# A change to a kernel

A Trainium2 kernel in raw Bass. Each change is traced through the code before it is run; then its result is given, and at the end why.

## The inputs

From the reference program:

~~~python
kernel_name = 'mk_adaln_d1_jaxref_r4_6c6e47'
_drawn_inputs = setup_inputs
def setup_inputs(seed: int=0):
    np.random.seed(seed)
    _w = jnp.asarray
    def _L0_attn_setup():
        import jax, jax.numpy as jnp
        import numpy as np
        D_MODEL = 256
        N_HEADS = 16
        HEAD_DIM = D_MODEL // N_HEADS
        NEG_INF = jnp.float32(-1e+30)
        def _alibi_causal_mask(S, dtype):
            q = jnp.arange(S)[:, None]
            k = jnp.arange(S)[None, :]
            return jnp.where(k <= q, -(q - k).astype(dtype), NEG_INF)
        key = jax.random.key(seed)
        ks = jax.random.split(key, 5)
        B, S, D = (4, 512, D_MODEL)
        scale = 1.0 / np.sqrt(D)
        x = jax.random.normal(ks[0], (B, S, D), dtype=jnp.float32)
        w_qkv = jax.random.normal(ks[1], (3 * D, D), dtype=jnp.float32) * scale
        b_qkv = jnp.zeros((3 * D,), dtype=jnp.float32)
        w_out = jax.random.normal(ks[2], (D, D), dtype=jnp.float32) * scale
        b_out = jnp.zeros((D,), dtype=jnp.float32)
        return {'x': x, 'w_qkv': w_qkv, 'b_qkv': b_qkv, 'w_out': w_out, 'b_out': b_out}
    _L0_attn_in = _L0_attn_setup()
    def _L0_ffn_setup():
        import jax, jax.numpy as jnp
        import numpy as np
        TOP_P = 0.3
        key = jax.random.key(seed)
        k1, k2, k3, k4 = jax.random.split(key, 4)
        B, S, D, H, E = (4, 1024, 256, 256, 8)
        x = jax.random.normal(k1, (B, S, D), dtype=jnp.float32)
        gate_W = jax.random.normal(k2, (E, D), dtype=jnp.float32) / np.float32(np.sqrt(D))
        expert_W = jax.random.normal(k3, (E, H, D), dtype=jnp.float32) / np.float32(np.sqrt(D))
        out_W = jax.random.normal(k4, (D, H), dtype=jnp.float32) / np.float32(np.sqrt(H))
        return {'x': x, 'gate_W': gate_W, 'expert_W': expert_W, 'out_W': out_W}
    _L0_ffn_in = _L0_ffn_setup()
    _L0_c = _w((lambda *s: np.random.randn(*s).astype(np.float32) * 0.05)(32, 256))
    _L0_wmod = _w((lambda *s: np.random.randn(*s).astype(np.float32) * 0.05)(256, 6 * 256) * 256 ** (-0.5))
    _d = {'L0_attn_x': _L0_attn_in['x'], 'L0_attn_w_qkv': _L0_attn_in['w_qkv'], 'L0_attn_b_qkv': _L0_attn_in['b_qkv'], 'L0_attn_w_out': _L0_attn_in['w_out'], 'L0_attn_b_out': _L0_attn_in['b_out'], 'L0_ffn_gate_W': _L0_ffn_in['gate_W'], 'L0_ffn_expert_W': _L0_ffn_in['expert_W'], 'L0_ffn_out_W': _L0_ffn_in['out_W'], 'L0_c': _L0_c, 'L0_wmod': _L0_wmod}
    _x0 = _d['L0_attn_x']
    _d['L0_attn_x'] = jax.random.normal(jax.random.fold_in(jax.random.key(seed), 1), (32, 512, 256), dtype=_x0.dtype)
    del _x0
    return _d
def setup_inputs(seed=0):
    import zlib
    import numpy as np
    out = dict(_drawn_inputs(seed))
    spreads = {'L0_attn_b_qkv': (0.0, 0.294), 'L0_attn_b_out': (0.0, 0.32)}
    factors = {}
    for name, (base, spread) in spreads.items():
        noise = np.random.default_rng([zlib.crc32(name.encode()), seed]).standard_normal(out[name].shape)
        drawn = base * np.exp(spread * noise) if base else spread * noise
        out[name] = jnp.asarray(drawn.astype(out[name].dtype))
    for name, factor in factors.items():
        out[name] = (out[name] * factor).astype(out[name].dtype)
    return out
~~~

## The kernel

This version passes the check below. Parts that the changes do not touch are left out, as marked.

~~~python
from contextlib import ExitStack
import numpy as np
import concourse.bass as bass
from concourse import mybir
F32 = mybir.dt.float32
F16 = mybir.dt.float16
BF16 = mybir.dt.bfloat16
ALU = mybir.AluOpType
ACT = mybir.ActivationFunctionType
AX = mybir.AxisListType
P = 128
WS = 16.0
FS = 4 * WS * WS
QONE = 64.0
EPS = 1e-5
# ... lines 16 to 24 stand in the diff
    6: [(0, "mt", 2, 0), (2, "gate", 0, -2)],
    7: [(0, "pv", 0, 0), (3, "qk", 2, 1), (3, "moe", 0, -2)],
    8: [(3, "mt", 3, 0)],
    9: [(0, "qk", 3, 1), (3, "moe", 1, -2)],
    10: [],
    11: [(0, "pv", 1, 0), (3, "moe", 2, -2)],
    12: [],
    13: [(0, "moe", 3, -2)],
# ... lines 33 to 39 stand in the diff
ACT_AT = {
    0: [(2, "hf_a", 0, 1)],
    1: [(0, "hh_a", 0, 1), (2, "negm", 1, 0), (2, "hf_a", 1, 1)],
    2: [(1, "hh_a", 1, 1), (2, "ou", 3, -1)],
    4: [(0, "qk_hi", 0, 1), (0, "qk_hi", 1, 1), (1, "hf_c", 0, -2), (1, "hh_c", 0, -2), (2, "hf_c", 1, -2),
# ... lines 45 to 55 left out
}
DVE_AT = {
    0: [(0, "rmax", 1, 0), (0, "ot", 0, -2), (3, "bn_c", 0, -2), (3, "ot", 1, -2)],
# ... lines 59 to 84 stand in the diff
    2: [(0, "load_z", 0, 1), (0, "load_o", 0, 1)],
    3: [(0, "load_c", 0, 2), (0, "store_rz", 0, 1)],
}
PE_END = {**PE_AT, 11: [(0, "pv", 1, 0)], 12: [(3, "out", 0, -1)], 13: [(3, "out", 1, -1)], 14: [], 15: [(3, "pv", 2, 0)]}
# ... lines 89 to 95 left out
LATE = {("gate", 0): GAIN, ("moe", 2): ROWS}
PE_SILU_T, PE_MOD_A, PE_QKV, PE_MOD_B, PE_TURNED, PE_LATE = 1, 2, 2, 6, 7, 7
HALF = 64
PARTS = 48
MX_ROWS = 49
# ... lines 101 to 107 stand in the diff
    QT = S // P
    DC = D // P
    E = gate_w.shape[0]
    HP = H // 2
    assert (S, D, QT, DC) == (512, 256, 4, 2) and E == 8
    ctx = ExitStack()
    with ctx:
        def sb(name, shape, dt):
            return ctx.enter_context(nc.sbuf_tensor(name, shape, dt))
        def sem(name):
            return ctx.enter_context(nc.semaphore(name))
        def dram(name, shape, dt):
            return nc.dram_tensor(name, shape, dt, kind="Internal").ap()
        ps = ctx.enter_context(nc.psum_tensor("ps", [P, 8, 512], F32))
        ST, MX, MISC = 0, 3, 6
        ident = sb("ident", [P, P], F32)
# ... lines 124 to 134 left out
        modT = sb("modT", [P, NB, 8], F32)
# ... lines 136 to 142 left out
        negm = sb("negm", [16, P], F16)
        xa = sb("xa", [P, QT, D], F32)
        xn_a = sb("xn_a", [P, QT, D], F32)
# ... lines 146 to 153 stand in the diff
        qk_st = sb("qk_st", [P, 2, 2, S], F16)
        ou = sb("ou", [P, 4, S], F32)
        oc = sb("oc", [P, DC, S], F32)
        zc = sb("zc", [64, P], F32)
        zr = sb("zr", [64, P], F32)
        rz = sb("rz", [P, DC, S], F32)
        om = sb("om", [P, DC, S], F32)
        oh = sb("oh", [P, DC, S], F16)
        ol = sb("ol", [P, DC, S], F16)
        xc = sb("xc", [P, QT, D], F32)
        xg = sb("xg", [P, QT, D], F32)
        ga_bc = sb("ga_bc", [P, 2, D], F32)
        gb_bc = sb("gb_bc", [P, D], F32)
# ... lines 167 to 172 stand in the diff
        xn_c = sb("xn_c", [P, QT, D], F32)
        st_c = sb("st_c", [P, QT, 6], F32)
        mv_c = sb("mv_c", [P, QT, 2], F32)
        ve_c = sb("ve_c", [P, QT], F32)
        nm_c = sb("nm_c", [P, QT], F32)
# ... lines 178 to 181 left out
        hl_c = sb("hl_c", [P, DC, S], F16)
# ... lines 183 to 193 left out
        zs = sb("zs", [P, QT, D], F32)
        zg = sb("zg", [P, QT, D], F32)
        res = sb("res", [P, QT, D], F32)
        neg_half = sb("neg_half", [P, QT], F32)
# ... lines 198 to 222 left out
        bo_bc, g_sgn = rows_of(xn_c, NB, 128, D), rows_of(xn_c, NB, 384, 2 * D)
        g_abs = rows_of(hf_c, NB, 0, 2 * D)
        wo_p = oc[:, 0, :].rearrange("p (k d) -> p k d", k=DC)
        wo_f = zs[:, 2:4, :]
        m_nat = om[:].rearrange("p a b -> p (a b)")[:, 0:4 * P + 4 * HALF]
        ow_t = zs[:, 0:2, :]
# ... lines 229 to 234 stand in the diff
        def sm(name):
            if name not in s:
# ... lines 237 to 244 stand in the diff
                     "aug_loaded", "st_ready", "exp_done", "pv_done", "ou_ready", "ou_stored",
                     "zc_loaded", "oc_loaded", "zr_ready", "rz_stored", "rz_loaded", "om_ready", "oh_ready",
                     "ol_ready", "out_ready", "ot_ready", "x1_ready", "xc_loaded", "ga_loaded", "xg_ready",
                     "lnc_stats", "lnc_aggr", "lnc_ready", "rsc_ready", "xnc_ready", "gb_loaded",
                     "t2_ready", "hfc_ready", "hhc_ready", "hlc_ready", "gate_ready", "gate_step", "gate_exp",
                     "scl_ready", "sel_loaded", "zb_ready", "zg_last", "res_last", "last_rows", "moe_ready", "z0_ready", "zs_ready", "zg_ready", "res_ready", "res_stored"):
            sm(name)
# ... lines 252 to 258 stand in the diff
        PRE = NB - 2
        TAIL = {("out", 0, PRE): (3, "mx_read", NB * 48), ("out", 1, PRE): (4, "mx_read", NB * 48),
                ("moe", 2, PRE - 1): (5, "mx_read", NB * 48), ("moe", 3, PRE - 1): (2, "exp_done", NB * 48),
                ("t2", 0, PRE): (3, "ot_ready", PRE * 2 + 1), ("t2", 1, PRE): (4, "ot_ready", PRE * 2 + 2),
                ("gate", 0, PRE): (5, "zs_ready", PRE * 4 - 1), ("out", 0, LAST): (6, "ou_ready", LAST * 4 + 3),
                ("out", 1, LAST): (7, "ou_ready", LAST * 4 + 4), ("moe", 0, PRE): (2, "zs_ready", PRE * 4),
# ... lines 265 to 269 left out
        def bank_of(name, n, b):
            return TAIL[name, n, b][0] if (name, n, b) in TAIL else MISC + BANK[name, n]
        def live(b):
            return 0 <= b < NB
        def iterations(eng, one, drain=None, end=0):
            for i in range(-2, NB + end if drain else NB + 2):
# ... lines 276 to 282 stand in the diff
                    if at == place and live(i + off) and not (name in early and i + off == 0):
                        steps[name](i + off, n)
# ... lines 285 to 288 left out
        SIDE = [(t, name, n, off) for t in range(SLOTS) for at, name, n, off in sorted(PE_AT.get(t, []), key=lambda x: x[0])]
        def before(name, n, b):
            at = [k for k, x in enumerate(SIDE) if x[1:3] == (name, n)][0]
            i = b - SIDE[at][3]
            for back in range(1, 3 * len(SIDE)):
                laps, k = divmod(at - back, len(SIDE))
                _, other, m, off = SIDE[k]
# ... lines 296 to 313 left out
        def _(sp):
            def ld(name, dst, src, **kw):
                sp.dma_start(dst, src, **kw).then_inc(s[name], 16)
# ... lines 317 to 322 stand in the diff
            ld("ld_q", b_raw, b_qkv[0:2 * D].rearrange("(c p) -> p c", p=P), allow_slow_non_contiguous=True)
            ld("ld_q", m_nat, mask_d)
            ld("ld_w", wm_nat[:, :, 3 * D:5 * D], wm[:, :, 3 * D:5 * D])
            ld("ld_w", wo_nat, w_out.rearrange("(k p) d -> p k d", p=P))
            ld("ld_w", ow_nat, out_w.rearrange("(k p) d -> p k d", p=P))
# ... lines 328 to 334 left out
            for n, part in enumerate((2, 5)):
                ld("ld_x", wg_nat[:, :, n, :], wm[:, :, part * D:(part + 1) * D])
# ... lines 337 to 344 stand in the diff
                for g in (n // 2 * 2, n // 2 * 2 + 1):
                    wait(sp, f"stack_loaded{g}", b * STACK_DMAS * 16)
# ... lines 347 to 350 left out
            def load_stack(b, g):
# ... lines 352 to 357 left out
                src = qk_d[:, c, at:at + 64].rearrange("k (a j r) l t -> k a j (r l) t", a=2, j=2)
                for j in range(2):
                    rows = slice(HALF * j, HALF * j + PARTS)
                    sp.dma_start(qs[rows, pr, :], src[0, :, j].rearrange("a r t -> r a t")).then_inc(done, 16)
                    sp.dma_start(kz[rows, pr, :], src[1, :, j].rearrange("a r t -> r a t")).then_inc(done, 16)
            def load_aug(b, g):
                wait(sp, "nm_ready", b * 4 + g + 1)
                sp.dma_start(qs[MX_ROWS::HALF, 2 * g:2 * g + 2, :].rearrange("j a (t q) -> j (a t) q", t=QT),
                             negm[:]).then_inc(s["aug_loaded"], 16)
            def last_rows():
                wait(sp, "va_ready", NB * 4)
                src = rows_d[LAST:NB, 0:2 * D].rearrange("o (k d) -> o k d", k=2).broadcast_to([P, 2, D])
                sp.dma_start(ga_last, src).then_inc(s["last_rows"], 16)
                sp.dma_start(gb_last, rows_d[LAST:NB, 2 * D:3 * D].broadcast_to([P, D])).then_inc(s["last_rows"], 16)
# ... lines 372 to 382 left out
            def store_ou(b, g):
# ... lines 384 to 392 left out
            def load_z(b, _):
# ... lines 394 to 399 left out
            def load_o(b, _):
# ... lines 401 to 404 left out
                src = ou_d.rearrange("(h r) t -> r h t", r=32)[0:HD]
                sp.dma_start(oc[:].rearrange("p c t -> p (c t)"), src).then_inc(s["oc_loaded"], 16)
            def store_rz(b, _):
# ... lines 408 to 412 left out
            def load_rz(b, _):
# ... lines 414 to 417 left out
                src = rz_d.rearrange("(o h) t -> o h t", o=1).broadcast_to([HD, H, S])
                sp.dma_start(rz[:].rearrange("p c t -> p (c t)"), src).then_inc(s["rz_loaded"], 16)
# ... lines 420 to 422 left out
            def load_ga(b, _):
# ... lines 424 to 428 left out
                src = rows_d[b:b + 1, 0:2 * D].rearrange("o (k d) -> o k d", k=2).broadcast_to([P, 2, D])
                sp.dma_start(ga_bc[:], src).then_inc(s["ga_loaded"], 16)
            def load_gb(b, _):
                wait(sp, "zg_ready", b * 2)
                wait(sp, "rows_stored", 16)
                sp.dma_start(gb_bc[:], rows_d[b:b + 1, 2 * D:3 * D].broadcast_to([P, D])).then_inc(
# ... lines 435 to 438 left out
            def drain():
# ... lines 440 to 445 left out
                    s["res_stored"], 16)
                wait(sp, "res_last", 1)
# ... lines 448 to 454 stand in the diff
                    play(i, t, SP_END if i == PRE else SP_AT, steps)
            iterations(sp, one, drain, -1)
            wait(sp, "res_stored", (NB + 1) * 16)
        @block.tensor
        def _(pe):
# ... lines 460 to 464 left out
            for c in range(DC):
                x_ = turn(22 + c, c_silu[:, c * P:(c + 1) * P], NB)
            x_.then_inc(s["set_pe"], 1)
            def modulation(bank, first, parts):
                for n, part in enumerate(parts):
                    for c in range(DC):
                        for k in range(DC):
                            col = part * D + c * P
                            x_ = mm(ps[:, bank, (2 * n + c) * NB:(2 * n + c + 1) * NB], wm_nat[:, k, col:col + P],
                                    c_silu_t[:, k, :], start=(k == 0), stop=(k == DC - 1))
                x_.then_inc(s["set_pe"], 1)
# ... lines 476 to 479 left out
            for n in range(12):
                x_ = turn(n, wq_nat[:, n % 6, n // 6 * P:(n // 6 + 1) * P])
                if n % 4 == 3:
                    x_.then_inc(s["set_pe"], 1)
# ... lines 484 to 486 left out
            def turn_weights():
# ... lines 488 to 492 left out
                for c in range(DC):
                    x_ = turn(16 + c, g_nat[:, c * P:(c + 1) * P], E)
                x_.then_inc(s["set_pe"], 1)
            def products(dst, pairs):
                for n, (a, b) in enumerate(pairs):
                    x_ = mm(dst, a, b, start=(n == 0), stop=(n == len(pairs) - 1))
                return x_
            def to(name, n, b):
                if (name, n, b) in TAIL:
                    bank, free, count = TAIL[name, n, b]
                    wait(pe, free, count)
                    return ps[:, bank, :]
                prev = before(name, n, b)
                if prev is not None:
                    pname, pn, pb = prev
                    if pb == -2:
                        wait(pe, "set_dve", LATE[pname, pn])
                        return ps[:, MISC + BANK[name, n], :]
                    rd, per = READ[pname]
                    wait(pe, rd, pb * per + (2 if pname == "gate" else pn + 1))
                return ps[:, MISC + BANK[name, n], :]
            def halves_c(b):
                return (hh_a, hl_a) if b == LAST else (hh_c, hl_c)
            def spread_z(b):
                wait(pe, "zr_ready", b + 1)
                wait(pe, "sel_loaded", 16)
                wait(pe, "exp_done", NB * 48)
                for c in range(DC):
                    for u in range(QT):
                        at = (c * QT + u) * P
                        x_ = mm(ps[:, c, u * P:(u + 1) * P], sel[:, at:at + P], zr[:], start=True, stop=True)
                x_.then_inc(s["zb_ready"], 1)
            def gate_rows():
                dst = to("gate", 0, -2)
                pe.wait_ge(s["ld_x"], X_LOADS * 16)
                for n in range(2):
                    for k in range(DC):
                        x_ = mm(dst[0:NB, n * D:(n + 1) * D], c_silu_t[:, k, :], wg_nat[:, k, n, :], start=(k == 0),
                                stop=(k == DC - 1))
                x_.then_inc(s["set_pe"], 1)
            def experts():
                pe.wait_ge(s["set_dve"], WO_P + 1)
                for c in range(DC):
                    for e in range(2):
                        for k in range(DC):
                            x_ = mm(ps[:, 2 - c, e * D:(e + 1) * D], ex_nat[:, e, k, c * P:(c + 1) * P], ow_t[:, k, :],
                                    start=(k == 0), stop=(k == DC - 1))
                x_.then_inc(s["set_pe"], 1)
            def bias_row():
                dst = to("moe", 2, -2)
                pe.wait_ge(s["set_dve"], GAIN)
                for c in range(DC):
# ... lines 545 to 556 stand in the diff
                for t in range(QT):
                    x_ = nc.tensor.transpose(dst[:, t * P:(t + 1) * P], xn_c[:, t, n * P:(n + 1) * P], ident[:])
                x_.then_inc(s["t2_ready"], 1)
            def qk(b, n):
                if (b, n) == (0, 0):
                    pe.wait_ge(s["set_dve"], WQKV)
                dst = to("qk", n, b)
                wait(pe, "hla_ready", (b + 1) * 2)
# ... lines 565 to 570 left out
                products(dst, pairs).then_inc(s["qk_ready"], 1)
            def v_(b, n):
                if (b, n) == (0, 0):
                    pe.wait_ge(s["set_dve"], WQKV)
                dst = to("v", n, b)
                wait(pe, "hla_ready", (b + 1) * 2)
                for u in range(2):
# ... lines 578 to 582 left out
                    x_ = products(dst[:, u * D:(u + 1) * D], pairs)
                x_.then_inc(s["v_ready"], 1)
            def mt(b, n):
                dst = to("mt", n, b)
                wait(pe, "mxt_ready", b * 4 + n + 1)
                nc.tensor.transpose(dst[0:16, 0:P], mxt[:, n, :], ident[:]).then_inc(s["mt_ready"], 1)
            def out_(b, n):
                dst = to("out", n, b)
                wait(pe, "ol_ready", (b + 1) * 2)
                for u in range(2):
# ... lines 593 to 597 left out
                    x_ = products(dst[:, u * D:(u + 1) * D], pairs)
                x_.then_inc(s["out_ready"], 1)
            def gate(b, _):
                hh_c, hl_c = halves_c(b)
                dst = to("gate", 0, b)
                wait(pe, "hlc_ready", (b + 1) * 2)
                for u in range(QT):
# ... lines 605 to 609 left out
                    x_ = products(dst[:, u * E:(u + 1) * E], pairs)
# ... lines 611 to 623 left out
            def score(b, h, n, m):
# ... lines 625 to 630 left out
                else:
                    kt, qt, w = CHUNK[n][m - 2 if n == 0 else m]
                    col = sum(c[2] for c in CHUNK[n][:m - 2 if n == 0 else m]) * P
                    x_ = mm(bank[:, col:col + w * P], kz[rows, h // 2, kt * P:(kt + 1) * P],
# ... lines 635 to 637 left out
            def row_score(b, pos, h, n, m):
# ... lines 639 to 641 left out
                if n == 0 and m < 2:
                    x_ = mm(bank.rearrange("p (t k) -> p t k", t=QT)[:, :, HALF * m:HALF * m + HALF], mask_key(m)[half],
                            EYE[half].rearrange("p (t k) -> p t k", t=QT), start=(m == 0), stop=False)
                else:
                    qt, kt, w, col = ROWS_AT[n][m - 2 if n == 0 else m]
                    x_ = mm(bank[:, col * P:(col + w) * P], qs[rows, h // 2, qt * P:(qt + 1) * P],
                            kz[rows, h // 2, kt * P:(kt + w) * P], start=(n > 0), stop=(n > 0 or m == 5))
                if m == MOVES[n] - 1:
                    x_.then_inc(s["mx_ready"], 1)
# ... lines 651 to 668 left out
            def weigh(b, g):
                dst = to("pv", g, b)
                wait(pe, "exp_done", b * 48 + 12 * (g + 1))
                wait(pe, "va_ready", b * 4 + g + 1)
                for kt in range(QT):
                    w = (QT - 1 - kt) * P
                    for j in range(4):
                        h = 4 * g + j
                        x_ = mm(dst[32 * j:32 * j + 32, kt * P:(kt + 1) * P], va[:, kt, h, :],
# ... lines 678 to 683 left out
                x_.then_inc(s["pv_done"], 1)
            def qk_first(b, n):
                if (b, n) == (0, 0):
                    modulation_b()
# ... lines 688 to 694 stand in the diff
                moe(PRE - 1, 3)
                t2(PRE, 0)
                t2(PRE, 1)
                spread_z(LAST)
                gate(PRE, 0)
# ... lines 700 to 708 left out
            def one(i):
                for t in range(SLOTS):
# ... lines 711 to 715 left out
                    play(i, t, PE_END if i == LAST else PE_AT, steps, both, late)
            iterations(pe, one, drain)
        @block.scalar
# ... lines 719 to 724 stand in the diff
                if n == 0 and h % 4 == 0:
                    wait(act, "pv_done", b * 4 + h // 4 - 1)
                wait(act, "st_ready", b * 48 + 3 * h + n + 1)
                at, w = [(0, 512), (512, 512), (1024, 256)][n]
                nc.scalar.activation(prob[:, h % 8, at:at + w], ps[:, ST + n, 0:w], ACT.Exp,
                                     scale=1.0 / FS).then_inc(s["exp_done"], 1)
            def turned(name, ready, mod, hf, hh_, hf_sem, hh_sem, hl_sem, users):
                def full(b, n):
                    wait(act, ready, b * 2 + n + 1)
                    wait(act, hl_sem, b * 2)
                    nc.scalar.activation(hf[:, n, :], ps[:, bank_of(name, n, b), :], ACT.Identity,
                                         bias=modT[:, b, mod + 2 + n:mod + 3 + n],
                                         scale=modT[:, b, mod + n:mod + n + 1]).then_inc(s[hf_sem], 1)
                def high(b, n):
                    hh = hh_a if b == LAST else hh_
                    wait(act, ready, b * 2 + n + 1)
                    for user, per in users if hh is hh_ else []:
                        wait(act, user, b * per)
                    nc.scalar.activation(hh[:, n, :], ps[:, bank_of(name, n, b), :], ACT.Identity,
                                         bias=modT[:, b, mod + 2 + n:mod + 3 + n],
                                         scale=modT[:, b, mod + n:mod + n + 1]).then_inc(s[hh_sem], 1)
                return full, high
            def qk_hi(b, n):
                if (b, n) == (0, 0):
                    act.wait_ge(s["set_dve"], FIRST)
                wait(act, "qk_ready", b * 4 + n + 1)
# ... lines 751 to 755 left out
                nc.scalar.activation(qk_st[:, k, 0, :], ps[:, MISC + BANK["qk", n], :], ACT.Identity,
                                     bias=bqk[:, 2 * k + n // 2:2 * k + n // 2 + 1]).then_inc(s["qk_hi"], 1)
            def vst_(b, n):
                wait(act, "v_ready", b * 2 + n + 1)
                wait(act, "va_ready", b * 4)
                nc.scalar.activation(vst[:, 2 * n:2 * n + 2, :],
                                     ps[:, MISC + BANK["v", n], :].rearrange("p (u d) -> p u d", u=2),
                                     ACT.Copy, scale=1.0 / WS).then_inc(s["v_evicted"], 1)
            def negm_(b, n):
                wait(act, "mt_ready", b * 4 + n + 1)
                wait(act, "aug_loaded", (b * 4 + n) * 16)
                nc.scalar.activation(negm[:], ps[0:16, MISC + BANK["mt", n], 0:P], ACT.Copy,
                                     scale=-1.0 / FS).then_inc(s["nm_ready"], 1)
            def z0_(b, n):
# ... lines 770 to 772 left out
                nc.scalar.activation(z0[:, n, :], ps[:, bank_of("moe", n, b), 0:D], ACT.Copy,
                                     scale=scl[:, 0, n:n + 1]).then_inc(s["z0_ready"], 1)
            def sums_out(b, g):
# ... lines 776 to 778 left out
                nc.scalar.activation(ou[:, g, :], ps[:, MISC + BANK["pv", g], :], ACT.Copy).then_inc(s["ou_ready"], 1)
            def gate_exp(b, _):
                wait(act, "gate_step", b * 8 + 2)
                wait(act, "gate_step", b * 8)
                nc.scalar.activation(gexp[:], gsub[:], ACT.Exp, scale=1.0 / WS).then_inc(s["gate_exp"], 1)
            def o_hi(b, c):
# ... lines 785 to 787 left out
                nc.scalar.activation(oh[:, c, :], om[:, c, :], ACT.Copy).then_inc(s["oh_ready"], 1)
            def one(i):
                if i == 0:
# ... lines 791 to 798 stand in the diff
                         ou=sums_out, gate_exp=gate_exp, oh=o_hi)
            def last_sums():
                act.wait_ge(s["ou_ready"], NB * 4)
# ... lines 802 to 824 left out
        def _(dve):
# ... lines 826 to 831 left out
            def stats(xt_, st, loaded, per, name, norm):
                def one_tile(b, t):
                    if b == LAST and per == 2:
                        xt = x1_last
                        wait(dve, loaded, b * 2 + 2)
                    elif b == PRE and per == 2:
                        xt = x1_pre
                        wait(dve, loaded, b * 2 + t // 2 + 1)
                    else:
                        xt = xt_
                        wait(dve, loaded, (b + 1) * 16 if per == 16 else b * 2 + t // 2 + 1)
# ... lines 843 to 859 stand in the diff
                kk = n % 2
                v.scalar_tensor_tensor(qk_st[:, kk, 1, :], ps[:, MISC + BANK["qk", n], :],
                                       bqk[:, 2 * kk + n // 2:2 * kk + n // 2 + 1], qk_st[:, kk, 0, :], ALU.add,
                                       ALU.subtract).then_inc(s["qk_lo"], 1)
            def ot_(b, n):
# ... lines 865 to 867 left out
                v.tensor_tensor(ot[:, 2 * n:2 * n + 2, :], ps[:, bank_of("out", n, b), :].rearrange("p (u d) -> p u d", u=2),
                                ga_bc[:, 0:1, :].broadcast_to([P, 2, D]), ALU.mult).then_inc(s["ot_ready"], 1)
            def zs_(b, n):
                wait(dve, "z0_ready", b * 4 + n + 1)
                wait(dve, "zg_ready", b * 2)
                v.scalar_tensor_tensor(zs[:, n, :], ps[:, bank_of("moe", n, b), D:2 * D], scl[:, 1, n:n + 1], z0[:, n, :],
                                       ALU.mult, ALU.add).then_inc(s["zs_ready"], 1)
# ... lines 875 to 884 left out
            def gate_sum(b, _):
                wait(dve, "gate_exp", b + 1)
                v.tensor_reduce(gsum[:], gexp[:], AX.X, ALU.add).then_inc(s["gate_step"], 1)
                did(b, 3)
                v.reciprocal(grec[:], gsum[:]).then_inc(s["gate_step"], 1)
            def gate_p(b, _):
                did(b, 4)
                v.tensor_tensor(gp[:], gexp[:], spread8(grec), ALU.mult).then_inc(s["gate_step"], 1)
                did(b, 5)
                v.tensor_scalar(gtop[:], gp[:], TOP_P, None, ALU.is_gt).then_inc(s["gate_step"], 1)
            def gate_count(b, _):
                did(b, 6)
                v.tensor_reduce(gcnt[:], gtop[:], AX.X, ALU.add).then_inc(s["gate_step"], 1)
                did(b, 7)
                v.tensor_scalar(gcnt0[:], gcnt[:], -1.0 / WS, float(E) / WS, ALU.mult, ALU.add).then_inc(s["gate_step"], 1)
            def gate_scale(b, _):
# ... lines 901 to 904 left out
                v.scalar_tensor_tensor(scl[:, 1, :], gcnt[:], 1.0 / WS, gp[:, :, 1], ALU.mult,
                                       ALU.mult).then_inc(s["scl_ready"], 1)
# ... lines 907 to 924 left out
            def invert(b, _):
                wait(dve, "zc_loaded", b * 16 + (64 if b == LAST else 16))
# ... lines 927 to 936 stand in the diff
            dve.wait_ge(s["set_act"], 1)
            step(v.tensor_scalar(c_exp, c_exp, 1.0, None, ALU.add))
            step(v.reciprocal(c_exp, c_exp))
            step(v.tensor_tensor(c_silu, c_exp, c_nat, ALU.mult))
# ... lines 941 to 949 left out
            def mods(bank, first):
                for n in range(2):
                    src = ps[:, bank, 2 * n * NB:2 * (n + 1) * NB].rearrange("p (c b) -> p c b", c=2)
# ... lines 953 to 1009 left out
                step(v.tensor_tensor(bo_bc, ps[0:NB, MISC + BANK["moe", 2], 0:D], bo_bc, ALU.add))
# ... lines 1011 to 1042 left out
                v.tensor_scalar(hf_a[:, n, :], ps[:, bank_of("t2", n, b), :], modT[:, b, 4 + n:5 + n],
                                modT[:, b, 6 + n:7 + n], ALU.mult, ALU.add).then_inc(s["hfc_ready"], 1)
# ... lines 1045 to 1066 left out
            def last_finish(n):
# ... lines 1068 to 1072 left out
                wait(dve, "hlc_ready", NB * 2)
                t = slice(2 * n, 2 * n + 2)
                v.tensor_tensor(zg_l[:, t, :], zs[:, t, :], gb_last.rearrange("p (o d) -> p o d", o=1).broadcast_to([P, 2, D]),
                                ALU.mult).then_inc(s["zg_last"], 1)
                wait(dve, "zg_last", 1)
                v.tensor_tensor(res_l[:, t, :], zg_l[:, t, :], x1_last[:, t, :], ALU.add).then_inc(s["res_last"], 1)
# ... lines 1079 to 1109 left out
        def _(pool):
            q = nc.gpsimd
            def norm(b, xt, xn, ve, nm, rs, ready, rs_sem, xn_sem, turned_sem, tiles=QT):
                wait(pool, ready, (b + 1) * 2)
                q.tensor_tensor(rs[:], ve[:], neg_half[:], ALU.pow).then_inc(s[rs_sem], 1)
                wait(pool, rs_sem, b + 1)
                wait(pool, turned_sem, b * 2)
# ... lines 1117 to 1122 stand in the diff
                    for name, per in users:
                        wait(pool, name, b * per)
                    q.tensor_tensor(hl[:, n, :], hf[:, n, :], hh[:, n, :], ALU.subtract).then_inc(s[hl_sem], 1)
                return low
            def spread(b, g):
                wait(pool, "v_evicted", (b + 1) * 2)
                wait(pool, "pv_done", b * 4 - (3 - g))
                q.tensor_scalar(va[:, :, 4 * g:4 * g + 4, 0:HD],
                                vst[:, :, 64 * g:64 * g + 64].rearrange("p t (h d) -> p t h d", h=4),
                                1.0, 0.0, ALU.mult, ALU.add).then_inc(s["va_ready"], 1)
            def normalise(b, c):
# ... lines 1134 to 1137 left out
                q.tensor_tensor(om[:, c, :], oc[:, c, :], rz[:, c, :], ALU.mult).then_inc(s["om_ready"], 1)
            def o_lo(b, c):
                wait(pool, "oh_ready", b * 2 + c + 1)
                wait(pool, "out_ready", b * 2)
                q.tensor_tensor(ol[:, c, :], om[:, c, :], oh[:, c, :], ALU.subtract).then_inc(s["ol_ready"], 1)
            def add_bias(b, _):
# ... lines 1144 to 1146 left out
                q.tensor_tensor(xg[:], xc[:], ga_bc[:, 1:2, :].broadcast_to([P, QT, D]), ALU.add).then_inc(s["xg_ready"], 1)
            def residual(b, n):
                x1_ = x1_pre if b == PRE else x1
                wait(pool, "ot_ready", b * 2 + n + 1)
                wait(pool, "xg_ready", b + 1)
# ... lines 1152 to 1158 stand in the diff
                                ALU.add).then_inc(s["x1_ready"], 1)
            def last_x1(n):
                b = LAST
                wait(pool, "ot_ready", b * 2 + n + 1)
                wait(pool, "xg_ready", b + 1)
                q.tensor_tensor(x1_last[:, 2 * n:2 * n + 2, :], ot[:, 2 * n:2 * n + 2, :], xg[:, 2 * n:2 * n + 2, :],
                                ALU.add).then_inc(s["x1_ready"], 1)
            def finish(b, n):
# ... lines 1167 to 1171 left out
                q.tensor_tensor(zg[:, t, :], zs[:, t, :], gb_bc[:].rearrange("p (o d) -> p o d", o=1).broadcast_to([P, 2, D]),
                                ALU.mult).then_inc(s["zg_ready"], 1)
                wait(pool, "zg_ready", b * 2 + n + 1)
                wait(pool, "res_stored", b * 16)
                q.tensor_tensor(res[:, t, :], zg[:, t, :], x1_[:, t, :], ALU.add).then_inc(s["res_ready"], 1)
            def one(i):
# ... lines 1178 to 1194 stand in the diff
                wait(pool, "x1_ready", LAST * 2)
                q.tensor_tensor(xg[:], xc[:], ga_last[:, 1:2, :].broadcast_to([P, QT, D]), ALU.add).then_inc(s["xg_ready"], 1)
            def last_finish(n):
# ... lines 1198 to 1200 left out
                wait(pool, "hlc_ready", NB * 2)
# ... lines 1202 to 1204 left out
                q.tensor_tensor(zg[:, t, :], zs[:, t, :], gb_last.rearrange("p (o d) -> p o d", o=1).broadcast_to([P, 2, D]),
                                ALU.mult).then_inc(s["zg_ready"], 1)
                wait(pool, "zg_ready", b * 2 + n + 1)
                q.tensor_tensor(res_l[:, t, :], zg[:, t, :], x1_last[:, t, :], ALU.add).then_inc(s["res_ready"], 1)
# ... lines 1209 to 1215 left out
                norm(LAST, x1_last, xn_c, ve_c, nm_c, rs_c, "lnc_ready", "rsc_ready", "xnc_ready", "t2_ready", tiles=2)
# ... lines 1217 to 1222 left out
def constants():
# ... lines 1224 to 1233 left out
    sel = (np.arange(HALF)[:, None, None] == 8 * (at[None, None, :] % 8) + at8).astype(np.float32).reshape(HALF, 8 * P)
    return {"ident": np.eye(P, dtype=np.float32), "mask": mask, "kaug": kaug, "qaug": qaug, "sel": sel}
def kernel(**inputs):
    import concourse.bacc as bacc
    from concourse.bass_utils import run_bass_kernel_spmd
# ... lines 1239 to 1244 stand in the diff
    out = nc.dram_tensor("out_0", shape, F32, kind="ExternalOutput").ap()
    build(nc, *args, out)
    r = run_bass_kernel_spmd(nc, [{f"in_{name}": a for name, a in arrays.items()}], core_ids=[0])
    return r.results[0]["out_0"]
~~~

## The check

Each version is built for the chip and then run in the instruction-level simulator with its race detector on. The run must end, and the outputs must be finite and agree with the reference within bounds. A version can fail by a data race, a semaphore race, a deadlock, NaN or inf, wrong values, a read of memory that it has not written, or a refusal by the build. The simulator fills memory that was never written with NaN and refuses most reads of bytes that still belong to an earlier tile.

## Change 1, to the kernel above

~~~diff
--- before.py
+++ after.py
@@ -16,9 +16,9 @@
 TOP_P = 0.3
 SLOTS = 16
 PE_AT = {
-    0: [(0, "out", 0, -2), (3, "ta", 0, 1)],
+    0: [(0, "out", 0, -2)],
     1: [(0, "out", 1, -2), (3, "mt", 1, 0)],
-    2: [(0, "ta", 1, 1), (2, "pv", 3, -1)],
+    2: [(2, "pv", 3, -1)],
     3: [],
     4: [(0, "qk", 0, 1), (0, "qk", 1, 1), (1, "t2", 0, -2)],
     5: [(1, "t2", 1, -2), (1, "v", 0, 1)],
@@ -33,7 +33,7 @@
     14: [(0, "v", 1, 1), (0, "mt", 0, 1)],
     15: [(0, "pv", 2, 0)],
 }
-BANK = {("ta", 0): 1, ("ta", 1): 0, ("mt", 1): 1, ("qk", 0): 1, ("qk", 1): 0, ("t2", 0): 1, ("t2", 1): 0,
+BANK = {("mt", 1): 1, ("qk", 0): 1, ("qk", 1): 0, ("t2", 0): 1, ("t2", 1): 0,
         ("mt", 2): 0, ("v", 0): 1, ("gate", 0): 0, ("qk", 2): 0, ("moe", 0): 1, ("mt", 3): 0, ("qk", 3): 1,
         ("moe", 1): 0, ("moe", 2): 0, ("moe", 3): 1, ("mt", 0): 1, ("v", 1): 0, ("out", 0): 0, ("out", 1): 0,
         ("pv", 0): 1, ("pv", 1): 1, ("pv", 2): 0, ("pv", 3): 1}
@@ -59,26 +59,26 @@
     1: [(3, "bn_c", 1, -2)],
     2: [(1, "bn_c", 2, -2), (1, "bn_c", 3, -2), (2, "ag_c", 0, -2)],
     4: [(0, "qk_lo", 0, 1), (1, "qk_lo", 1, 1), (1, "invert", 0, -1)],
-    5: [(0, "rmax", 2, 0)],
+    3: [(1, "bn_a", 0, 2), (3, "bn_a", 1, 2)],
+    5: [(1, "bn_a", 2, 2), (3, "bn_a", 3, 2), (0, "rmax", 2, 0)],
     6: [(1, "gate_max", 0, -2), (3, "gate_rest", 0, -2)],
-    7: [(3, "bn_a", 0, 2), (3, "bn_a", 1, 2), (3, "rmax", 3, 0)],
+    7: [(0, "ag_a", 0, 2), (3, "rmax", 3, 0)],
     8: [(0, "qk_lo", 2, 1), (0, "zs", 0, -2)],
-    10: [(0, "qk_lo", 3, 1), (1, "bn_a", 2, 2), (2, "zs", 1, -2), (2, "bn_a", 3, 2)],
-    11: [(0, "ag_a", 0, 2)],
+    10: [(0, "qk_lo", 3, 1), (2, "zs", 1, -2)],
     12: [(3, "zs", 2, -2)],
     13: [(1, "zs", 3, -2), (1, "rmax", 0, 1)],
 }
 POOL_AT = {
     0: [(0, "hl_a", 0, 2), (0, "hl_a", 1, 2), (0, "norm_c", 0, -1), (0, "xg", 0, 0), (0, "hl_c", 0, -1),
-        (0, "spread", 3, 1), (0, "hl_c", 1, -1), (0, "om", 0, 0), (0, "om", 1, 0), (0, "ol", 0, 0), (0, "ol", 1, 0),
+        (0, "spread", 3, 1), (0, "hl_c", 1, -1), (0, "rs_a", 0, 3), (0, "om", 0, 0), (0, "om", 1, 0), (0, "ol", 0, 0), (0, "ol", 1, 0),
         (0, "finish", 0, -1), (0, "norm_a", 0, 3)],
     1: [(0, "finish", 1, -1), (0, "x1", 0, 0), (0, "x1", 1, 0), (0, "spread", 0, 2), (0, "spread", 1, 2)],
     6: [(0, "spread", 2, 2)],
 }
 SP_AT = {
-    0: [(0, "store_qk", 0, 2), (0, "store_qk", 1, 2), (0, "load_a", 0, 3), (0, "load_stack", 0, 2),
+    0: [(0, "store_qk", 0, 2), (0, "store_qk", 1, 2), (0, "load_a", 0, 3), (0, "load_t", 0, 3), (0, "load_stack", 0, 2),
         (0, "load_aug", 2, 1), (0, "load_rz", 0, 0), (0, "load_aug", 3, 1), (0, "load_stack", 1, 2),
-        (0, "store_ou", 0, 1), (0, "store_qk", 3, 2), (0, "store_qk", 2, 2)],
+        (0, "store_ou", 0, 1), (0, "store_mr", 0, 3), (0, "store_qk", 3, 2), (0, "store_qk", 2, 2), (0, "load_mr", 0, 3)],
     1: [(0, "load_stack", 2, 2), (0, "load_aug", 0, 2), (0, "store_ou", 1, 1), (0, "store_res", 0, -1),
         (0, "store_ou", 2, 1), (0, "load_gb", 0, 0), (0, "load_stack", 3, 2), (0, "load_ga", 0, 1),
         (0, "load_aug", 1, 2), (0, "store_ou", 3, 1)],
@@ -101,7 +101,7 @@
 ST_ROWS = 50
 STACK_DMAS = 4
 NEG = -1e30
-def build(nc, x, w_qkv, b_qkv, w_out, b_out, gate_w, expert_w, out_w, cond, wmod,
+def build(nc, x, x_turned, w_qkv, b_qkv, w_out, b_out, gate_w, expert_w, out_w, cond, wmod,
           ident_d, mask_d, kaug_d, qaug_d, sel_d, out):
     NB, S, D = x.shape
     H, HD = 16, 16
@@ -146,8 +146,10 @@
         st_a = sb("st_a", [P, QT, 6], F32)
         mv_a = sb("mv_a", [P, QT, 2], F32)
         ve_a = sb("ve_a", [P, QT], F32)
-        nm_a = sb("nm_a", [P, QT], F32)
-        rs_a = sb("rs_a", [P, QT], F32)
+        mr_a = sb("mr_a", [P, 2 * QT], F32)
+        nm_a, rs_a = mr_a[:, 0:QT], mr_a[:, QT:2 * QT]
+        mr_bc = sb("mr_bc", [P, P, 2, QT], F32)
+        xt_a = sb("xt_a", [P, DC, S], F32)
         hf_a = sb("hf_a", [P, DC, S], F32)
         hh_a = sb("hh_a", [P, DC, S], F16)
         hl_a = sb("hl_a", [P, DC, S], F16)
@@ -167,6 +169,7 @@
         ot = sb("ot", [P, QT, D], F32)
         x1 = sb("x1", [P, QT, D], F32)
         x1_last, x1_pre = xn_a, xa
+        xn_t = xn_a[:].rearrange("p (c u) d -> p c (u d)", c=DC)
         sel = rz[0:HALF].rearrange("p c t -> p (c t)")
         ga_last, gb_last = vst[:, 0:2, :], vst[:, 2, :]
         zg_l = om[:].rearrange("p c (u d) -> p (c u) d", u=2)
@@ -229,6 +232,7 @@
         qk_d = dram("qk_d", [2, 2, P, 3, S], F16)
         ou_d = dram("ou_d", [4 * P, S], F32)
         rz_d = dram("rz_d", [H, S], F32)
+        mr_d = dram("mr_d", [P, 2 * QT], F32)
         rows_d = dram("rows_d", [NB, 3 * D], F32)
         block = ctx.enter_context(nc.Block())
         s = {}
@@ -237,8 +241,8 @@
                 s[name] = sem(name)
             return s[name]
         for name in ("ld_c", "ld_m", "ld_q", "ld_w", "ld_x", "set_dve", "set_pe", "set_act", "set_ready", "rows_stored", "kaug_loaded",
-                     "xa_loaded", "lna_stats", "lna_aggr", "lna_ready", "rsa_ready", "xna_ready",
-                     "ta_ready", "hfa_ready", "hha_ready", "hla_ready", "qk_ready", "qk_hi", "qk_lo",
+                     "xa_loaded", "xt_loaded", "mr_stored", "mr_loaded", "xs_ready", "lna_stats", "lna_aggr", "lna_ready", "rsa_ready", "xna_ready",
+                     "hfa_ready", "hha_ready", "hla_ready", "qk_ready", "qk_hi", "qk_lo",
                      "qk_stored0", "qk_stored1", "qk_stored2", "qk_stored3", "stack_loaded0", "stack_loaded1",
                      "stack_loaded2", "stack_loaded3", "mxt_ready",
                      "v_ready", "v_evicted", "va_ready", "mx_ready", "mx_read", "mt_ready", "nm_ready",
@@ -252,7 +256,7 @@
         def wait(eng, name, value):
             if value > 0:
                 eng.wait_ge(s[name], value)
-        READ = {"ta": ("hha_ready", 2), "qk": ("qk_lo", 4), "mt": ("nm_ready", 4), "t2": ("hhc_ready", 2),
+        READ = {"qk": ("qk_lo", 4), "mt": ("nm_ready", 4), "t2": ("hhc_ready", 2),
                 "gate": ("gate_step", 8), "moe": ("zs_ready", 4), "v": ("v_evicted", 2), "out": ("ot_ready", 2),
                 "pv": ("ou_ready", 4)}
         LAST = NB - 1
@@ -276,7 +280,7 @@
                 one(i)
             if drain:
                 drain()
-        early = ("load_a", "bn_a", "ag_a", "norm_a")
+        early = ("load_a", "load_t", "store_mr", "load_mr", "bn_a", "ag_a", "rs_a", "norm_a")
         def play(i, t, table, steps, part=None, late={}):
             for place in range(4):
                 for at, name, n, off in table.get(t, []):
@@ -317,6 +321,7 @@
             ld("ld_c", c_nat, cond)
             ld("ld_c", ident[:], ident_d)
             sp.dma_start(xa[:], x[0].rearrange("(t p) d -> p t d", p=P)).then_inc(s["xa_loaded"], 16)
+            sp.dma_start(xt_a[:], x_turned[0].rearrange("(c p) t -> p c t", p=P)).then_inc(s["xt_loaded"], 16)
             wm = wmod.rearrange("(k p) n -> p k n", p=P)
             ld("ld_m", wm_nat[:, :, 0:2 * D], wm[:, :, 0:2 * D])
             ld("ld_q", wq_nat, w_qkv.rearrange("(k p) d -> p k d", p=P))
@@ -337,8 +342,20 @@
             ld("ld_x", bo_bc, b_out.rearrange("(o d) -> o d", o=1).broadcast_to([NB, D]))
             ld("ld_x", bv[:], b_qkv[2 * D:3 * D].rearrange("(a c r) -> r a c", c=DC, r=HD), allow_slow_non_contiguous=True)
             sp.wait_ge(s["kaug_loaded"], 64)
+            def load_t(b, _):
+                wait(sp, "xna_ready", b * DC)
+                sp.dma_start(xt_a[:], x_turned[b].rearrange("(c p) t -> p c t", p=P)).then_inc(s["xt_loaded"], 16)
+            def store_mr(b, _):
+                wait(sp, "rsa_ready", b + 1)
+                wait(sp, "mr_loaded", b * 16)
+                sp.dma_start(mr_d, mr_a[:]).then_inc(s["mr_stored"], 16)
+            def load_mr(b, _):
+                wait(sp, "mr_stored", (b + 1) * 16)
+                wait(sp, "xna_ready", b * DC)
+                src = mr_d.rearrange("(o p) k -> o (p k)", o=1).broadcast_to([P, P * 2 * QT])
+                sp.dma_start(mr_bc[:].rearrange("p a k t -> p (a k t)"), src).then_inc(s["mr_loaded"], 16)
             def load_a(b, _):
-                wait(sp, "xna_ready", b * QT)
+                wait(sp, "lna_stats", b * QT)
                 sp.dma_start(xa[:], x[b].rearrange("(t p) d -> p t d", p=P)).then_inc(s["xa_loaded"], 16)
             def store_qk(b, n):
                 wait(sp, "qk_lo", b * 4 + n + 1)
@@ -448,7 +465,7 @@
                 sp.dma_start(out[LAST, 2 * P:].rearrange("(t p) d -> p t d", p=P), res_l[:, 2:4, :]).then_inc(
                     s["res_stored"], 16)
             steps = dict(load_stack=load_stack, store_ou=store_ou, load_gb=load_gb, load_aug=load_aug, load_c=load_c,
-                         store_qk=store_qk, load_a=load_a, load_z=load_z, load_o=load_o, load_ga=load_ga, store_rz=store_rz,
+                         store_qk=store_qk, load_a=load_a, load_t=load_t, store_mr=store_mr, load_mr=load_mr, load_z=load_z, load_o=load_o, load_ga=load_ga, store_rz=store_rz,
                          load_rz=load_rz, store_res=store_res)
             def one(i):
                 for t in range(SLOTS):
@@ -545,12 +562,6 @@
                     x_ = mm(dst[0:NB, 0:D], bv_rep[:, c, :], wo_f[:, c, :], start=(c == 0), stop=(c == DC - 1))
                 x_.then_inc(s["set_pe"], 1)
             late = {("gate", 0): gate_rows, ("moe", 2): bias_row}
-            def ta(b, n):
-                dst = to("ta", n, b)
-                wait(pe, "xna_ready", (b + 1) * QT)
-                for t in range(QT):
-                    x_ = nc.tensor.transpose(dst[:, t * P:(t + 1) * P], xn_a[:, t, n * P:(n + 1) * P], ident[:])
-                x_.then_inc(s["ta_ready"], 1)
             def t2(b, n):
                 dst = to("t2", n, b)
                 wait(pe, "xnc_ready", (b + 1) * QT)
@@ -688,7 +699,7 @@
                 qk(b, n)
                 if (b, n) == (0, 1):
                     turn_weights()
-            steps = dict(ta=ta, t2=t2, qk=qk_first, v=v_, mt=mt, out=out_, gate=gate, moe=moe, pv=weigh)
+            steps = dict(t2=t2, qk=qk_first, v=v_, mt=mt, out=out_, gate=gate, moe=moe, pv=weigh)
             def drain():
                 weigh(LAST, 3)
                 moe(PRE - 1, 2)
@@ -719,6 +730,11 @@
         def _(act):
             act.wait_ge(s["ld_c"], C_LOADS * 16)
             nc.scalar.activation(c_exp, c_nat, ACT.Exp, scale=-1.0).then_inc(s["set_act"], 1)
+            act.wait_ge(s["rsa_ready"], 1)
+            act.dma_start(mr_d, mr_a[:]).then_inc(s["mr_stored"], 16)
+            act.wait_ge(s["mr_stored"], 16)
+            act.dma_start(mr_bc[:].rearrange("p a k t -> p (a k t)"),
+                          mr_d.rearrange("(o p) k -> o (p k)", o=1).broadcast_to([P, P * 2 * QT])).then_inc(s["mr_loaded"], 16)
             act.wait_ge(s["set_ready"], 2)
             act.wait_ge(s["set_dve"], MOD_A)
             def exp(b, h, n):
@@ -791,8 +807,17 @@
                     act.wait_ge(s["set_dve"], WEIGHTS)
                 for t in range(SLOTS):
                     play(i, t, ACT_END if i == LAST else ACT_AT, steps, lambda i, t, n: live(i) and exp(i, t, n))
-            hf_a_, hh_a_ = turned("ta", "ta_ready", 0, hf_a, hh_a, "hfa_ready", "hha_ready", "hla_ready",
-                                  [("v_ready", 2), ("qk_ready", 4)])
+            def hf_a_(b, n):
+                wait(act, "xna_ready", b * DC + n + 1)
+                wait(act, "hla_ready", b * 2)
+                nc.scalar.activation(hf_a[:, n, :], xn_t[:, n, :], ACT.Identity, bias=modT[:, b, 2 + n:3 + n],
+                                     scale=modT[:, b, n:n + 1]).then_inc(s["hfa_ready"], 1)
+            def hh_a_(b, n):
+                wait(act, "xna_ready", b * DC + n + 1)
+                wait(act, "v_ready", b * 2)
+                wait(act, "qk_ready", b * 4)
+                nc.scalar.activation(hh_a[:, n, :], xn_t[:, n, :], ACT.Identity, bias=modT[:, b, 2 + n:3 + n],
+                                     scale=modT[:, b, n:n + 1]).then_inc(s["hha_ready"], 1)
             hf_c_, hh_c_ = turned("t2", "t2_ready", 4, hf_c, hh_c, "hfc_ready", "hhc_ready", "hlc_ready",
                                   [("moe_ready", 4), ("gate_ready", 1)])
             steps = dict(hf_a=hf_a_, hh_a=hh_a_, hf_c=hf_c_, hh_c=hh_c_, qk_hi=qk_hi, vst=vst_, negm=negm_, z0=z0_,
@@ -843,17 +868,17 @@
                     wait(dve, norm, b * QT)
                     v.bn_stats(st[:, t, :], xt[:, t, :]).then_inc(s[name], 1)
                 return one_tile
-            def aggregate(st, mv, ve, nm, names, norm, rs):
+            def aggregate(st, mv, ve, nm, names, norm, per, rs):
                 s_st, s_ag, s_rdy = names
                 def whole(b, _):
-                    wait(dve, norm, b * QT)
+                    wait(dve, norm, b * per)
                     wait(dve, s_st, (b + 1) * QT)
                     for t in range(QT):
                         v.bn_aggr(mv[:, t, :], st[:, t, :]).then_inc(s[s_ag], 1)
                     wait(dve, s_ag, (b + 1) * QT)
                     wait(dve, rs, b)
                     v.tensor_scalar(ve[:], mv[:, :, 1], EPS, None, ALU.add).then_inc(s[s_rdy], 1)
-                    v.tensor_scalar(nm[:], mv[:, :, 0], -1.0, None, ALU.mult).then_inc(s[s_rdy], 1)
+                    v.tensor_scalar(nm, mv[:, :, 0], -1.0, None, ALU.mult).then_inc(s[s_rdy], 1)
                 return whole
             def qk_lo(b, n):
                 wait(dve, "qk_hi", b * 4 + n + 1)
@@ -927,10 +952,10 @@
                 wait(dve, "rz_stored", b * 16)
                 v.reciprocal(zr[:], zc[:]).then_inc(s["zr_ready"], 1)
             steps = dict(
-                bn_a=stats(xa, st_a, "xa_loaded", 16, "lna_stats", "xna_ready"),
+                bn_a=stats(xa, st_a, "xa_loaded", 16, "lna_stats", "lna_aggr"),
                 bn_c=stats(x1, st_c, "x1_ready", 2, "lnc_stats", "xnc_ready"),
-                ag_a=aggregate(st_a, mv_a, ve_a, nm_a, ("lna_stats", "lna_aggr", "lna_ready"), "xna_ready", "rsa_ready"),
-                ag_c=aggregate(st_c, mv_c, ve_c, nm_c, ("lnc_stats", "lnc_aggr", "lnc_ready"), "xnc_ready", "rsc_ready"),
+                ag_a=aggregate(st_a, mv_a, ve_a, nm_a, ("lna_stats", "lna_aggr", "lna_ready"), "mr_stored", 16, "rsa_ready"),
+                ag_c=aggregate(st_c, mv_c, ve_c, nm_c[:], ("lnc_stats", "lnc_aggr", "lnc_ready"), "xnc_ready", QT, "rsc_ready"),
                 qk_lo=qk_lo, ot=ot_, zs=zs_, gate_max=gate_max, gate_rest=gate_rest, gate_sum=gate_sum, gate_p=gate_p,
                 gate_count=gate_count, gate_scale=gate_scale, invert=invert, rmax=rows_max)
             dve.wait_ge(s["ld_c"], C_LOADS * 16)
@@ -1117,6 +1142,23 @@
                 for t in range(tiles):
                     q.tensor_scalar(xn[:, t, :], xt[:, t, :], nm[:, t:t + 1], rs[:, t:t + 1], ALU.add,
                                     ALU.mult).then_inc(s[xn_sem], 1)
+            def rs_a_(b, _):
+                wait(pool, "lna_ready", (b + 1) * 2)
+                wait(pool, "mr_stored", b * 16)
+                q.tensor_tensor(rs_a, ve_a[:], neg_half[:], ALU.pow).then_inc(s["rsa_ready"], 1)
+            def norm_a(b, _):
+                wait(pool, "mr_loaded", (b + 1) * 16)
+                wait(pool, "xt_loaded", (b + 1) * 16)
+                wait(pool, "hfa_ready", b * 2)
+                wait(pool, "hha_ready", b * 2)
+                for c in range(DC):
+                    x_ = xt_a[:, c, :].rearrange("p (t a) -> p t a", t=QT)
+                    q.tensor_tensor(x_, x_, mr_bc[:, :, 0, :].rearrange("p a t -> p t a"), ALU.add).then_inc(s["xs_ready"], 1)
+                for c in range(DC):
+                    wait(pool, "xs_ready", b * DC + c + 1)
+                    q.tensor_tensor(xn_t[:, c, :].rearrange("p (t a) -> p t a", t=QT),
+                                    xt_a[:, c, :].rearrange("p (t a) -> p t a", t=QT),
+                                    mr_bc[:, :, 1, :].rearrange("p a t -> p t a"), ALU.mult).then_inc(s["xna_ready"], 1)
             def lo_part(hf_sem, hh_sem, hl_sem, hf, hh, hl, users):
                 def low(b, n):
                     wait(pool, hh_sem, b * 2 + n + 1)
@@ -1152,7 +1194,7 @@
                 wait(pool, "lnc_stats", b * QT)
                 wait(pool, "xnc_ready", b * QT)
                 if b == PRE:
-                    wait(pool, "xna_ready", NB * QT)
+                    wait(pool, "lna_stats", NB * QT)
                 else:
                     wait(pool, "res_ready", b * 2)
                 q.tensor_tensor(x1_[:, 2 * n:2 * n + 2, :], ot[:, 2 * n:2 * n + 2, :], xg[:, 2 * n:2 * n + 2, :],
@@ -1178,17 +1220,18 @@
                 for t in range(SLOTS):
                     play(i, t, POOL_END if i == PRE else POOL_AT, steps)
             steps = dict(
-                norm_a=lambda b, _: norm(b, xa, xn_a, ve_a, nm_a, rs_a, "lna_ready", "rsa_ready", "xna_ready", "ta_ready"),
+                norm_a=norm_a, rs_a=rs_a_,
                 norm_c=lambda b, _: norm(b, x1_pre if b == PRE else x1, xn_c, ve_c, nm_c, rs_c, "lnc_ready", "rsc_ready", "xnc_ready", "t2_ready"),
                 hl_a=lo_part("hfa_ready", "hha_ready", "hla_ready", hf_a, hh_a, hl_a, [("v_ready", 2), ("qk_ready", 4)]),
                 hl_c=lo_part("hfc_ready", "hhc_ready", "hlc_ready", hf_c, hh_c, hl_c, [("moe_ready", 4), ("gate_ready", 1)]),
                 spread=spread, om=normalise, ol=o_lo, xg=add_bias, x1=residual, finish=finish)
             q.memset(neg_half[:], -0.5).then_inc(s["set_ready"], 1)
             pool.wait_ge(s["set_ready"], 1)
-            steps["norm_a"](0, 0)
+            steps["rs_a"](0, 0)
             q.memset(va[:], 1.0)
             q.memset(mxp[:], -3e38).then_inc(s["set_ready"], 1)
             pool.wait_ge(s["set_ready"], 2)
+            steps["norm_a"](0, 0)
             def last_bias():
                 wait(pool, "xc_loaded", NB * 16)
                 wait(pool, "last_rows", 32)
@@ -1239,6 +1282,8 @@
     nc = bacc.Bacc("TRN2", target_bir_lowering=False, num_devices=1)
     arrays = {name: np.ascontiguousarray(inputs[name]) for name in _INS}
     arrays.update(constants())
+    turned = np.ascontiguousarray(np.swapaxes(arrays["L0_attn_x"], 1, 2))
+    arrays = {"L0_attn_x": arrays["L0_attn_x"], "x_turned": turned, **arrays}
     args = [nc.dram_tensor(f"in_{name}", a.shape, mybir.dt.from_np(a.dtype), kind="ExternalInput").ap()
             for name, a in arrays.items()]
     shape = arrays["L0_attn_x"].shape
~~~

### Trace

1. The diff, hunk by hunk.
   - `PE_AT` and `BANK` lose `ta`; the two MISC banks lose one user each.
   - `DVE_AT`: `bn_a` 0/1 move from slot 7 to slot 3, 2/3 from slot 10 to slot 5, and `ag_a` from 11 to 7.
   - `POOL_AT` gains `rs_a` (offset 3). `SP_AT[0]` gains `load_t`, `store_mr`, `load_mr`.
   - `build` takes `x_turned`. New SBUF: `mr_a` (replacing `nm_a`, `rs_a`), `mr_bc`, `xt_a`. `xn_t` is a view of `xn_a`, and `mr_d` is in DRAM.
   - Semaphores `xt_loaded`, `mr_stored`, `mr_loaded`, `xs_ready` are added and `ta_ready` goes. `READ` loses `ta`. `early` grows.
   - SP prologue loads `xt_a`. `load_a` now waits on `lna_stats`.
   - PE `ta` is removed. ACT prologue stores and loads `mr` for batch 0. `hf_a_` and `hh_a_` read `xn_t`.
   - DVE `aggregate` takes `per`. Pool gets `rs_a_` and a new `norm_a`. `residual` at PRE waits on `lna_stats`. The host builds the turned array.

2. New operands. `mr_bc` is `[P, P, 2, QT]` F32, 128*2*4*4 = 4096 bytes a partition. `xt_a` is 2*512*4 = 4096 bytes. All new Pool operands lie in SBUF. `mr_bc[:, :, 0, :].rearrange("p a t -> p t a")` has shape [P, 4, 128], equal to `xt_a[:, c, :]` seen as `(t a)`. In `mr_d`, row p holds nm for t = 0..3 and then rs, which the flat broadcast lays out as `a k t`. Token t*128+a thus meets its own mean and scale. Legal and correctly indexed.

3. Argument order: `{"L0_attn_x": ..., "x_turned": turned, **arrays}` keeps the first two keys in place, which fits `build(nc, x, x_turned, w_qkv, ...`, given that `x` was first before. This closes.

4. Batch 0. ACT first does `.then_inc(s["set_act"], 1)` and then waits `rsa_ready` 1. Pool runs `steps["rs_a"](0, 0)` after `neg_half` is set. Its `lna_ready` 2 comes from the DVE prologue, whose printed part waits `set_act` 1, already issued by then. ACT stores `mr_d`, waits for 16, and loads `mr_bc`. Pool `norm_a(0)` waits `mr_loaded` 16 and `xt_loaded` 16. Both DMAs wait for full counts, as the Trainium skill's DMA page requires for landed data. The exact place of `bn_a(0)` and `ag_a(0)` is left out; nothing printed blocks them.

5. Reuse of the new buffers for batch b.
   - `store_mr` waits `mr_loaded` b*16, so `mr_d` is not overwritten during its read.
   - `load_mr` waits `mr_stored` (b+1)*16, and `xna_ready` b*2 for the previous reader of `mr_bc`.
   - `load_t` waits `xna_ready` b*2, so `xt_a` is free.
   - `ag_a` waits `mr_stored` b*16 before rewriting `nm_a`; `rs_a_` waits the same before `rs_a`.
   - The in-place add is separated from the multiply by `xs_ready` b*2+c+1.

   Each semaphore has one outstanding DMA. No race is found here.

6. `xn_t` against ACT: `norm_a` waits `hfa_ready` b*2 and `hha_ready` b*2 before overwriting, which covers both ACT readers. `x1_pre` is `xa`; its last reader now is `bn_a`, and `lna_stats` NB*QT covers all of them. This closes.

7. Queue order. Does each `load_a` still come before the `bn_a` that needs it? `iterations` starts at i = -2, and `play` runs places 0 to 3 within a slot, list order within a place. SP at i = -2, slot 0, every entry at place 0, begins:
   - `store_qk` n=0, offset 2: b = 0, `wait(sp, "qk_lo", b * 4 + n + 1)`, so `qk_lo` >= 1.
   - `store_qk` n=1: `qk_lo` >= 2.
   - `load_a`, offset 3: b = 1, `lna_stats` >= 4, and then the DMA that brings `xa_loaded` to 32.

   The prologue loads only `x[0]` into `xa` in the printed lines, and `early` skips only b = 0.

8. DVE for the same values. `qk_lo` has offset 1, so `qk_lo(0, 0)` and `qk_lo(0, 1)` run at i = -1, slot 4. `bn_a` has offset 2, so at i = -1 it serves b = 1, and the new line `3: [(1, "bn_a", 0, 2), (3, "bn_a", 1, 2)]` puts it in slot 3. Its wait is `wait(dve, loaded, (b + 1) * 16 if per == 16 ...`, which is `xa_loaded` >= 32.

   At i = -2, `bn_a` is b = 0 and skipped, and `qk_lo` is b = -1 and not live. So DVE reaches `bn_a(1, 0)` with `qk_lo` at 0. It waits for `xa_loaded` 32; SP issues that load only after `qk_lo` reaches 2; and both increments stand behind `bn_a(1, 0)` in the DVE stream. This is a cycle of two in-order queues.

9. Can anything break the cycle? Dictionary order does not matter, since `table.get(t, [])` picks by slot. `qk_lo` is not in `early`, and no printed line issues it in the prologue. The DVE `one` is among the lines left out, but its table is keyed by slot like those of the printed engines.

   The old table had `7: [(3, "bn_a", 0, 2), ...`, after the slot 4 `qk_lo` pair, so there `load_a(1)` could be issued first. The old wait inside `load_a` (`xna_ready` b*QT) was not the point; the preceding `store_qk` pair sets the order.

10. A middle trip: SP i = 3 waits `qk_lo` 21 and 22 (b = 5) before `load_a(6)`. DVE i = 4, slot 3, runs `bn_a(6, 0)`, which needs `load_a(6)`, ahead of `qk_lo(5, 0)` in slot 4. The same inversion holds every trip, so it is not a start-up accident; the run stops at the first, b = 1.

11. The other new SP waits. `store_mr(i+3)` needs `rs_a(i+3)` from Pool iteration i and `ag_a(i+3)` from DVE iteration i+1, slot 7. Pool puts `rs_a` after `hl_c` and before `om`, and `load_rz(i)` precedes `store_mr` on SP. `load_mr` follows `store_qk` n=3 and n=2, whose `qk_lo` steps are DVE slots 8 and 10, after `ag_a`. No second cycle is found there.

12. Weighing: addressing, reuse and semaphore counts of the new path hold. The one fault is DVE slot 3 waiting for an SP load queued behind two stores that need DVE slot 4. It does not depend on timing and comes before any output is stored. The forecast is a deadlock at the first batch after batch 0.

Verdict before the run: it deadlocks (chance of passing: 6 in 100).

### Result

The version deadlocked.

~~~text
DeadlockException: Deadlock detected!
simulate(): machine quiescent with 26 timeline(s) still parked — deadlock:
  core 0 I-25937: parked on SemWait { wait: SyncWait { sync_type: semaphore, id: 136, ant_name: Some("v_ready"), wait_mode: sem_ge_imm, wait_value: Some(1), wait_reg: None }, receive_overhead_ns: 8 }
  core 0 I-32156: parked on SemWait { wait: SyncWait { sync_type: semaphore, id: 111, ant_name: Some("xa_loaded"), wait_mode: sem_ge_imm, wait_value: Some(32), wait_reg: None }, receive_overhead_ns: 11 }
  core 0 I-3425: parked on SemWait { wait: SyncWait { sync_type: semaphore, id: 105, ant_name: Some("set_dve"), wait_mode: sem_ge_imm, wait_value: Some(19), wait_reg: None }, receive_overhead_ns: 29 }
[cut]
~~~

## Trying a fix

Steps 7 to 9 found it: the park on `xa_loaded` 32 is `bn_a(1, 0)`, ahead of `qk_lo`. A repair must put `bn_a` behind `qk_lo` and `invert`: hoisting `load_a` to the front of its slot would leave `store_rz`, awaiting `invert`, before it.

~~~diff
--- before.py
+++ after.py
@@ -59,6 +59,5 @@
     1: [(3, "bn_c", 1, -2)],
     2: [(1, "bn_c", 2, -2), (1, "bn_c", 3, -2), (2, "ag_c", 0, -2)],
-    4: [(0, "qk_lo", 0, 1), (1, "qk_lo", 1, 1), (1, "invert", 0, -1)],
-    3: [(1, "bn_a", 0, 2), (3, "bn_a", 1, 2)],
+    4: [(0, "qk_lo", 0, 1), (1, "qk_lo", 1, 1), (1, "invert", 0, -1), (2, "bn_a", 0, 2), (3, "bn_a", 1, 2)],
     5: [(1, "bn_a", 2, 2), (3, "bn_a", 3, 2), (0, "rmax", 2, 0)],
     6: [(1, "gate_max", 0, -2), (3, "gate_rest", 0, -2)],
~~~

In slot 4, places 0 and 1 issue both `qk_lo` steps and `invert` before `bn_a` at places 2 and 3, so `store_rz`, the two `store_qk` and then `load_a` can proceed. `bn_a` 2 and 3 stay in slot 5, `ag_a` in slot 7. No count or buffer changes. What remains is a fault hidden by the first one, in the `mr_d` path or in lines left out; steps 5, 6 and 11 make that less likely. Chance of passing: 80 in 100.

The patched version passed the check.

The run confirms that no wait is left hanging and that no hidden fault shows; the patched version was not run on a chip. The patch cures the fault: a slot later for `bn_a` 0 and 1 is all that it gives up, and the turned path stays whole. That `store_rz` waits for `invert` is a guess at left-out lines, and hoisting `load_a` alone was not run. The word "must" in the try is too strong: issuing `load_a` ahead of both the `store_qk` pair and the `store_rz` of the trip before could also break the cycle, but no such version was run. No other place needs mending.

## Why change 1 failed

The rule comes from the code: each engine's stream waits in order, so a wait at its head holds all that stands behind it. The Trainium skill gives VectorE's queue as strict FIFO and puts a DMA's semaphore wait on the issuing sequencer, so a chip would hang too; not run. Before the change `bn_a` sat at slots 7 and 10, after the slot 4 steps.

The trace in hindsight. Steps 7 and 8 decided it, and the message and the patched version bear them out.

For `load_mr`, step 11 holds by the printed tables: at i = -2 `store_qk` 3 and 2 serve batch 0, whose `qk_lo` 3 and 2 stand at i = -1, slots 10 and 8, after `ag_a` for batch 1 at i = -1, slot 7. The patched version leaves these steps where they were.

Step 4 left the batch 0 place of `bn_a` and `ag_a` open, and step 9 left DVE's `one` open; the pass with only `bn_a` 0 and 1 moved agrees with step 9.

To carry over. When a step moves to an earlier slot in one engine's table, find the instruction in the other engine's queue that raises the count it waits for, and check that neither that instruction nor anything queued ahead of it waits, directly or through a further engine, for a step now behind the moved one.
